# A change to a kernel

A Trainium2 kernel in raw Bass. Each change is traced through the code before it is run; then its result is given, and at the end why.

## The inputs

From the reference program:

~~~python
kernel_name = 'mk_audio_tower_d1_tok_audfeat512_r4_9cf363'
~~~

The reference program's inputs, by name, type and shape:

~~~text
x: float32 [64, 750, 2]
L0_tok_W: float32 [256, 128]
L0_tok_b: float32 [128]
L0_tok_gamma: float32 [128]
L0_tok_beta: float32 [128]
L0_attn_in_proj_w: float32 [384, 128]
L0_attn_in_proj_b: float32 [384]
L0_attn_out_proj_w: float32 [128, 128]
L0_attn_out_proj_b: float32 [128]
L0_attn_t: float32 [8]
L0_ffn_router_w: float32 [16, 128]
L0_ffn_gate_w: float32 [16, 128, 256]
L0_ffn_up_w: float32 [16, 128, 256]
L0_ffn_down_w: float32 [16, 256, 128]
~~~

## The kernel

This version passes the check below. Parts that the changes do not touch are left out, as marked.

~~~python
from contextlib import ExitStack
import numpy as np
import concourse.bass as bass
from concourse import mybir
F32 = mybir.dt.float32
U32 = mybir.dt.uint32
I32 = mybir.dt.int32
ALU = mybir.AluOpType
ACT = mybir.ActivationFunctionType
AX_X = mybir.AxisListType.X
P = 128
B = 64
S = 10
T = S // 2
D = 128
H = 8
DH = D // H
E = 16
F = 256
TOPK = 2
TOK = B * S
CHUNKS = S + 1
WROW = 2 * F + F
MAXB = TOK // P
NOV = (TOK * TOPK - E) // P
BLK = E + 1
ROWS = E * TOK
ROW = D + 2
NBUF = 4
FILL = 10
EPS_TOK = 1e-3
EPS_LN = 1e-5
FAR = -1e30
C_ID = 0
C_TRI = C_ID + P
C_ONE = C_TRI + P
C_HEAD = C_ONE + P
C_IOTA = C_HEAD + (2 * S - 1) * H
C_EBASE = C_IOTA + E
C_PAR = C_EBASE + E
C_DIST = C_PAR + P
C_HALF = C_DIST + T * S
C_THR = C_HALF + T
C_BLK = C_THR + MAXB - 1
C_DST = C_BLK + NOV
C_WQKV = C_DST + TOPK * T
C_WOUT = C_WQKV + 3 * D
C_WROUTE = C_WOUT + D
C_BQKV = C_WROUTE + E
C_END = C_BQKV + 3
def constants():
    p = np.arange(P)
    c = np.zeros((P, C_WQKV), np.float32)
    c[:, C_ID:C_ID + P] = np.eye(P)
    c[:, C_TRI:C_TRI + P] = p[:, None] < p[None, :]
    c[:, C_ONE:C_ONE + P] = 1.0
    c[:, C_HEAD + (S - 1) * H:C_HEAD + S * H] = (p[:, None] // DH == np.arange(H)[None, :]) * DH ** -0.5
    c[:, C_IOTA:C_IOTA + E] = np.arange(E)
    c[0, C_EBASE:C_EBASE + E] = np.arange(E) * TOK
    c[0:2, C_PAR:C_PAR + P] = np.arange(2)[:, None] == p[None, :] // B
    q = 2 * np.arange(T)[None, :, None] + np.arange(2)[:, None, None]
    c[0:2, C_DIST:C_DIST + T * S] = (-(q - np.arange(S)[None, None, :]) ** 2.0).reshape(2, T * S)
    c[:, C_HALF:C_HALF + T] = -0.5
    c[:, C_THR:C_THR + MAXB - 1] = P * np.arange(1, MAXB)
    c[:, C_BLK:C_BLK + NOV] = np.arange(NOV)
    dst = P * (TOPK * np.arange(T)[None, :] + np.arange(TOPK)[:, None])
    c[:, C_DST:C_WQKV] = dst.reshape(1, -1) + p[:, None]
    return c
def audio_tower(nc, first, rows_d, gb, t_head, table, expert_w, out):
    with ExitStack() as ctx:
        def sb(name, shape, dt=F32):
            return ctx.enter_context(nc.sbuf_tensor(name, shape, dt))
        def sem(name):
            return ctx.enter_context(nc.semaphore(name))
        ps = ctx.enter_context(nc.psum_tensor("ps", [P, 8, 512], F32))
# ... lines 76 to 80 left out
        zeros = sb("zeros", [P, P])
        gbo = sb("gbo", [P, 3, D])
        headT = sb("headT", [2, H])
        cst = sb("cst", [P, C_END])
# ... lines 85 to 112 left out
        h2 = sb("h2", [P, T, D])
        pay = sb("pay", [P, TOPK, T, ROW])
# ... lines 115 to 122 left out
        ed = sb("ed", [P, T])
        ed1 = sb("ed1", [P, T])
# ... lines 125 to 134 left out
        eob = sb("eob", [1, NOV])
        eor = sb("eor", [1, NOV])
        eor2 = sb("eor2", [1, NOV])
        ctl = sb("ctl", [1, 1 + 2 * NOV], I32)
        blank = sb("blank", [P, FILL, ROW])
        xs = sb("xs", [P, NBUF, ROW])
        meta = sb("meta", [P, BLK + NOV, 2])
        xsT = sb("xsT", [P, NBUF, P])
        sg = sb("sg", [P, NBUF, F])
        hid = sb("hid", [P, 2, F])
        hidT = sb("hidT", [P, 2, 2, P])
        ys = sb("ys", [P, NBUF, D])
        yi = sb("yi", [P, NBUF], U32)
        yb = sb("yb", [P, TOPK, T, D])
        acc = sb("acc", [P, T, D])
        fin = sb("fin", [P, T, D])
        disp = nc.dram_tensor("disp", [ROWS, ROW], F32).ap()
        ybuf = nc.dram_tensor("ybuf", [TOPK * TOK, D], F32).ap()
        in_first = sem("in_first")
        in_rows = sem("in_rows")
# ... lines 155 to 159 left out
        zeros_set = sem("zeros_set")
        ones_set = sem("ones_set")
        s_blank = sem("s_blank")
# ... lines 163 to 196 left out
        h2_ready = sem("h2_ready")
# ... lines 198 to 209 left out
        xs_over = sem("xs_over")
        xs_used = sem("xs_used")
# ... lines 212 to 214 left out
        sg_ready = sem("sg_ready")
        hid_ready = sem("hid_ready")
        hidT_ps = sem("hidT_ps")
        hidT_ready = sem("hidT_ready")
        y_ps = sem("y_ps")
        y_ready = sem("y_ready")
        y_taken = sem("y_taken")
        y_out = [sem(f"y_out{u}") for u in range(NBUF)]
        y_over = sem("y_over")
        over_done = sem("over_done")
        yb_in = [sem(f"yb_in{n}") for n in range(2)]
        fin_ready = sem("fin_ready")
        s_out = sem("s_out")
        ident = cst[:, C_ID:C_ID + P]
        outW = cst[:, C_WOUT:C_WOUT + D]
        routeW = cst[:, C_WROUTE:C_WROUTE + E]
        SCORES = (0, 4, 5, 6, 7)
        HEADS, ROUTE = 1, 2
        VALUES = 5
        IDLE = 7
        FREED = 3
        SENT = (0, 1, 2, 4, 8, TOPK * T)
        EARLY = 2
        GATE, ROWS_T, HID_T, RESULT = (0, 1, 3, 4), 5, 6, (7, 2)
        FIRST_ROWS = (5, 6, 7)
        HALVES = ((0, 3), (3, T))
        def products(engine, i, a=0, b=S):
            return engine.tensor_tensor(
                prod[:, i, a * P:b * P].rearrange("p (k r b) -> p k r b", k=b - a, r=2),
                qT[:, i * P:(i + 1) * P].rearrange("p (r b) -> p r b", r=2).unsqueeze(1)
                .broadcast_to([P, b - a, 2, B]),
                kT[:, a * B:b * B].rearrange("p (k b) -> p k b", k=b - a).unsqueeze(2)
                .broadcast_to([P, b - a, 2, B]), ALU.mult)
        def filled(t):
            return cst[:, C_EBASE:C_EBASE + E] if t == 0 else cum[:, t - 1, :]
        def weighted_values(engine, i):
            return engine.tensor_tensor(
                prodv[:, i % 2, :].rearrange("p (n d) -> p n d", d=DH),
                v[:, :].rearrange("p (n d) -> p n d", d=DH),
                pn[:, i % 2, :].unsqueeze(2).broadcast_to([P, S * H, DH]), ALU.mult)
        def twice(t):
            return (xnT[:, 2 * t:2 * t + 2, :, :],
                    ps[:, t, P:2 * P].rearrange("p (r b) -> p r b", r=2).unsqueeze(2).broadcast_to([P, 2, 2, B]))
        def stream_ps(t):
            return ps[:, SCORES[t], 3 * P:3 * P + D]
        block = ctx.enter_context(nc.Block())
        @block.sync
        def _(sp):
            sp.dma_start(xw[:, :], first).then_inc(in_first, 16)
            sp.dma_start(headT[:, :], t_head.partition_broadcast(2)).then_inc(in_head, 16)
            sp.wait_ge(s_blank, 2)
            sp.wait_ge(in_table, 16)
            sp.dma_start(disp.rearrange("(p n r) c -> p n (r c)", p=P, r=FILL),
                         blank[:, :, :].rearrange("p r c -> p (r c)").unsqueeze(1)
                         .broadcast_to([P, ROWS // P // FILL, FILL * ROW])).then_inc(s_filled, 16)
            for g in range(0, E, NBUF):
                sp.dma_start(expW[:, g * WROW:(g + NBUF) * WROW],
                             expert_w[:, g * WROW:(g + NBUF) * WROW]).then_inc(in_expert, 16)
            sp.wait_ge(s_disp, 16 * T * TOPK)
            for u in range(NBUF):
                sp.dma_start(xs[:, u, :], disp[u * TOK:u * TOK + P, :]).then_inc(xs_in[u], 16)
            with sp.Fori(1, E // NBUF) as g:
                for u in range(NBUF):
                    row = sp.snap((g * NBUF + u) * TOK)
                    sp.wait_ge(xs_used, g * NBUF + (u - NBUF + 1))
                    sp.dma_start(xs[:, u, :], disp[bass.ds(row, P), :]).then_inc(xs_in[u], 16)
            sp.wait_ge(ctl_ready, 1)
            n_over = sp.value_load(ctl[0:1, 0:1], min_val=0, max_val=NOV)
            row = sp.value_load(ctl[0:1, 1 + NOV:2 + NOV], min_val=0, max_val=ROWS // P - 1) * P
            sp.wait_ge(xs_used, E - NBUF + 1)
            sp.dma_start(xs[:, 0, :], disp[bass.ds(row, P), :]).then_inc(xs_in[0], 16)
            with sp.If(n_over > 1):
                with sp.Fori(1, NOV) as i:
                    with sp.If(i < n_over):
                        row = sp.snap(sp.value_load(ctl[0:1, bass.ds(i + (1 + NOV), 1)],
                                                    min_val=0, max_val=ROWS // P - 1) * P)
                        sp.wait_ge(y_ready, i + E)
                        sp.dma_start(xs[:, 0, :], disp[bass.ds(row, P), :]).then_inc(xs_over, 16)
                        sp.wait_ge(y_over, i * 16)
                        sp.sem_inc(over_done, 1)
            for u in range(NBUF):
                sp.wait_ge(y_out[u], 16 * (E // NBUF + (u == 0)))
            yv = ybuf.rearrange("(t j p) c -> j p t c", j=TOPK, p=P)
            for n in range(TOPK):
                sp.dma_start(yb[:, n, :, :], yv[n]).then_inc(yb_in[n], 16)
            sp.wait_ge(fin_ready, 1)
            sp.dma_start(out.rearrange("b (t r) d -> r b t d", r=2)[0], fin[0:B, :, :]).then_inc(s_out, 16)
            sp.wait_ge(s_out, 16 * 2)
        @block.gpsimd
        def _(pool):
            nc.gpsimd.memset(blank[:, :, :], 0.0).then_inc(s_blank, 1)
            pool.wait_ge(s_blank, 1)
            nc.gpsimd.memset(blank[:, :, D:D + 1], float(4 * TOPK * TOK)).then_inc(s_blank, 1)
            pool.wait_ge(in_table, 16)
            def power(n, a, b):
                pool.wait_ge(var_ready, n)
                nc.gpsimd.tensor_tensor(rstd[:, a:b], mve[:, a:b], cst[:, C_HALF + a:C_HALF + b],
                                        ALU.pow).then_inc(rstd_ready, 1)
            for n in range(4):
                power(1 + n, *HALVES[n % 2])
            pool.wait_ge(in_ln, 16)
            pool.wait_ge(h_ready, 2)
            nc.gpsimd.tensor_tensor(hb[:, :, :], h[:, :, :], gbo[:, 2, :].unsqueeze(1).broadcast_to([P, T, D]),
                                    ALU.add).then_inc(hb_ready, 1)
            pool.wait_ge(k_ready, 1)
            pool.wait_ge(q_ready, 1)
            for i in range(EARLY, T):
                products(nc.gpsimd, i).then_inc(prod_ready, 1)
            def weigh(i):
                pool.wait_ge(v_ready, 1)
                pool.wait_ge(pn_ready, i + 1)
                weighted_values(nc.gpsimd, i).then_inc(pv_ready, 1)
            def dispatch(t, j):
                if t == 0 and j == 0:
                    pool.wait_ge(s_filled, 16)
                pool.wait_ge(slot_ready, t + 1)
                pool.wait_ge(x2_ready, TOPK * t + j + 1)
                nc.gpsimd.indirect_dma_start(
                    out=disp, out_offset=bass.IndirectOffsetOnAxis(ap=slot[:, t, j:j + 1], axis=0),
                    in_=pay[:, j, t, :], in_offset=None).then_inc(s_disp, 16)
            def scale_and_shift(t):
                pool.wait_ge(stats_ready, t + 1)
                nc.gpsimd.tensor_scalar(mve[:, t:t + 1], mv[:, t, 1:2], EPS_LN, None, ALU.add).then_inc(pl, 1)
                pool.wait_ge(pl, 3 * t + 1)
                nc.gpsimd.tensor_tensor(rstd[:, t:t + 1], mve[:, t:t + 1], cst[:, C_HALF + t:C_HALF + t + 1],
                                        ALU.pow).then_inc(pl, 1)
                pool.wait_ge(pl, 3 * t + 2)
                nc.gpsimd.tensor_scalar(nmr[:, t:t + 1], mv[:, t, 0:1], rstd[:, t:t + 1], -1.0,
                                        ALU.mult, ALU.mult).then_inc(pl, 1)
                pool.wait_ge(pl, 3 * t + 3)
                pool.sem_inc(nmr_ready, 1)
            weigh(1)
            sent = 0
            for j in range(T + 1):
# ... lines 349 to 354 left out
                sent = SENT[j]
            def scatter(u, done):
                nc.gpsimd.indirect_dma_start(
                    out=ybuf, out_offset=bass.IndirectOffsetOnAxis(ap=yi[:, u:u + 1], axis=0),
                    in_=ys[:, u, :], in_offset=None, bounds_check=TOPK * TOK - 1,
                    oob_is_err=False).then_inc(done, 16)
            with pool.Fori(0, E // NBUF) as g:
                for u in range(NBUF):
                    pool.wait_ge(y_ready, g * NBUF + (u + 1))
                    pool.sem_inc(y_taken, 1)
                    scatter(u, y_out[u])
            pool.wait_ge(y_ready, BLK)
            scatter(0, y_out[0])
            n_over = pool.value_load(ctl[0:1, 0:1], min_val=0, max_val=NOV)
            with pool.If(n_over > 1):
                with pool.Fori(1, NOV) as i:
                    with pool.If(i < n_over):
                        pool.wait_ge(y_ready, i + BLK)
                        pool.sem_inc(y_taken, 1)
                        scatter(1, y_over)
        @block.scalar
        def _(act):
            act.wait_ge(tokB_clear, 1)
            act.dma_start(tokB[0:1, :], rows_d).then_inc(in_rows, 16)
            act.dma_start(gbo[:, :, :].rearrange("p a d -> p (a d)"), gb.partition_broadcast(P)).then_inc(in_ln, 16)
            act.dma_start(cst[:, :], table).then_inc(in_table, 16)
            act.wait_ge(ones_set, 1)
            nc.scalar.activation(actw[:, :], ones[0:1, 0:1], ACT.Exp)
            act.wait_ge(in_table, 16)
            for t in range(0, T, 2):
                act.wait_ge(xnT_ps, t + 1)
                nc.scalar.copy(*twice(t)).then_inc(xnT_even, 1)
            act.wait_ge(qk_ps, 1)
            nc.scalar.activation(kT[:, :], ps[:, 0:2, :].rearrange("p a b -> p (a b)")[:, 0:TOK],
                                 ACT.Identity, bias=cst[:, C_BQKV + 1:C_BQKV + 2]).then_inc(k_ready, 1)
            act.wait_ge(v_ps, 1)
            nc.scalar.copy(v[:, :], ps[:, VALUES:VALUES + 3, :].rearrange("p a b -> p (a b)")[:, 0:S * D]
                           ).then_inc(v_ready, 1)
            def exponent(i):
                act.wait_ge(sub_ready, i + 1)
                nc.scalar.activation(ex[:, i % 2, :], sc[:, i % 2, :], ACT.Exp).then_inc(exp_ready, 1)
            def take_scores(i):
                act.wait_ge(sT_ps, i + 1)
                nc.scalar.copy(sT[:, i, :], ps[0:S * H, SCORES[i], P:2 * P]).then_inc(sT_ready, 1)
            def normalised(t, n):
                act.wait_ge(nmr_ready, t + 1)
                nc.scalar.activation(pay[:, n, t, 0:D], stream_ps(t), ACT.Identity,
                                     bias=nmr[:, t:t + 1], scale=rstd[:, t:t + 1]).then_inc(x2_ready, 1)
# ... lines 403 to 406 left out
            for j in range(T + 1):
# ... lines 408 to 413 left out
                if j < T:
                    act.wait_ge(o_ps, j + 1)
                    nc.scalar.activation(oT[:, j, :], ps[:, HEADS, 0:P], ACT.Identity,
                                         bias=cst[:, C_BQKV + 2:C_BQKV + 3]).then_inc(oT_ready, 1)
                if j == 1:
                    exponent(3)
                if j >= 1:
                    act.wait_ge(x2T_ps, t + 1)
                    nc.scalar.copy(x2T[:, t, :], ps[:, ROUTE, 0:P]).then_inc(x2T_ready, 1)
                    normalised(t, 1)
                if j == 0:
# ... lines 425 to 427 left out
                if j >= 1:
                    act.wait_ge(top_ready, t + 1)
                    nc.scalar.activation(ed[:, t:t + 1], top[:, t, 0:1], ACT.Exp, bias=top[:, t, 1:2],
                                         scale=-1.0).then_inc(ed_ready, 1)
            nc.scalar.activation(actw[:, :], ones[0:1, 0:1], ACT.Silu)
            def take_rows(b, src, e, bank=ROWS_T):
                act.wait_ge(xsT_ps, e + 1)
                nc.scalar.copy(xsT[:, b, :], ps[:, bank, 0:P]).then_inc(xsT_ready, 1)
                nc.scalar.copy(meta[:, bass.ds(e, 1), :].rearrange("p a c -> p (a c)"),
                               xs[:, src, D:ROW]).then_inc(xs_used, 1)
            def silu(b, e):
                act.wait_ge(g_ps, e + 1)
                nc.scalar.activation(sg[:, b, :], ps[:, GATE[b], 0:F], ACT.Silu).then_inc(sg_ready, 1)
            AHEAD = 3
            for e in range(AHEAD):
                take_rows(e, e, e, FIRST_ROWS[e])
            with act.Fori(0, E // NBUF - 1) as g:
                for u in range(NBUF):
                    silu(u, g * NBUF + u)
                    take_rows((u + AHEAD) % NBUF, (u + AHEAD) % NBUF, g * NBUF + (u + AHEAD))
            for e in range(E - NBUF, BLK):
                silu(e % NBUF, e)
                if e + AHEAD < BLK:
                    take_rows((e + AHEAD) % NBUF, (e + AHEAD) % NBUF, e + AHEAD)
            n_over = act.value_load(ctl[0:1, 0:1], min_val=0, max_val=NOV)
            with act.If(n_over > 1):
                with act.Fori(1, NOV) as i:
                    with act.If(i < n_over):
                        take_rows(0, 0, i + E)
                        silu(0, i + E)
            act.wait_ge(fin_ready, 1)
            act.dma_start(out.rearrange("b (t r) d -> r b t d", r=2)[1], fin[B:P, :, :]).then_inc(s_out, 16)
        @block.vector
        def _(dve):
            count = [0]
            def mark(ins):
                count[0] += 1
                ins.then_inc(dv, 1)
                return count[0]
            def need(step):
                dve.wait_ge(dv, step)
            nc.vector.memset(tokB[:, :], 0.0).then_inc(tokB_clear, 1)
            nc.vector.memset(zeros[:, :], 0.0).then_inc(zeros_set, 1)
            nc.vector.memset(ones[:, :], 1.0).then_inc(ones_set, 1)
            nc.vector.memset(ctl[:, :], 0).then_inc(hid_ready, 1)
            dve.wait_ge(in_ln, 16)
            def centre(n, a, b):
# ... lines 475 to 483 left out
                need(aggregated)
                nc.vector.tensor_scalar(mve[:, a:b], mv[:, a:b, 1], EPS_TOK, None, ALU.add).then_inc(var_ready, 1)
                return mark(nc.vector.scalar_tensor_tensor(pg[:, b - 1, :], ps[:, b - 1, 0:D], mv[:, b - 1, 0:1],
                                                           gbo[:, 0, :], ALU.subtract, ALU.mult))
# ... lines 488 to 502 left out
            def normal(n, a, b):
                dve.wait_ge(rstd_ready, n)
                for t in range(a, b):
                    nc.vector.tensor_scalar(xn[:, t, :], h[:, t, :], mv[:, t, 0:1], rstd[:, t:t + 1],
                                            ALU.subtract, ALU.mult).then_inc(xn_ready, 1)
            (a0, b0), (a1, b1) = HALVES
            c0 = centre(1, a0, b0)
# ... lines 510 to 523 left out
            dve.wait_ge(in_table, 16)
            need(mark(nc.vector.tensor_tensor(
                bias[:, :, :].rearrange("r t (k h) -> r (t k) h", h=H),
                cst[0:2, C_DIST:C_DIST + T * S].unsqueeze(2).broadcast_to([2, T * S, H]),
                sig[:, 3, :].unsqueeze(1).broadcast_to([2, T * S, H]), ALU.mult)))
            nc.vector.tensor_scalar(bias[:, :, :], bias[:, :, :], FAR, None, ALU.max).then_inc(bias_ready, 1)
            nc.vector.tensor_copy(pay[:, :, :, D], cst[:, C_DST:C_WQKV].rearrange("p (j t) -> p j t", j=TOPK))
            dve.wait_ge(qk_ps, 2)
            nc.vector.tensor_scalar(qT[:, :], ps[:, 2:4, :].rearrange("p a b -> p (a b)")[:, 0:TOK],
                                    cst[:, C_BQKV:C_BQKV + 1], None, ALU.add).then_inc(q_ready, 1)
            dve.wait_ge(k_ready, 1)
            dve.wait_ge(q_ready, 1)
            for i in range(EARLY):
                for a in range(0, S, S // 2):
                    products(nc.vector, i, a, a + S // 2).then_inc(prod_first, 1)
            def minus_max(i):
                b = i % 2
                dve.wait_ge(scores_ps, i + 1)
                s = ps[:, SCORES[i], 0:S * H].rearrange("p (k h) -> p k h", h=H)
                need(mark(nc.vector.tensor_reduce(mx[:, b, :], s.rearrange("p k h -> p h k"), AX_X, ALU.max)))
                nc.vector.tensor_tensor(
                    sc[:, b, :].rearrange("p (k h) -> p k h", h=H), s,
                    mx[:, b, :].unsqueeze(1).broadcast_to([P, S, H]), ALU.subtract).then_inc(sub_ready, 1)
            def stream_stats(t):
                dve.wait_ge(a_ps, t + 1)
                need(mark(nc.vector.bn_stats(stats[:, t, :], stream_ps(t))))
                nc.vector.bn_aggr(mv[:, t, :], stats[:, t, :]).then_inc(stats_ready, 1)
            def softmax_and_slots(i, t):
# ... lines 552 to 556 left out
                    b = i % 2
                    dve.wait_ge(exp_ready, i + 1)
                    total = mark(nc.vector.tensor_reduce(den[:, b, :], ex[:, b, :].rearrange("p (k h) -> p h k", h=H),
                                                         AX_X, ALU.add))
                if place:
                    need(one)
                    best = mark(nc.vector.reciprocal(pay[:, 0, t, D + 1:ROW], ed1[:, t:t + 1]))
                    dve.wait_ge(rank_ps, t + 1)
                    picked = mark(nc.vector.tensor_tensor(
                        spick[:, t, :, :], oh[:, t, :, :],
                        ps[:, SCORES[t], 2 * P:2 * P + E].unsqueeze(1).broadcast_to([P, TOPK, E]), ALU.mult))
                if soft:
                    need(total)
                    inverse = mark(nc.vector.reciprocal(rden[:, b, :], den[:, b, :]))
                if place:
                    need(best)
                    mark(nc.vector.tensor_tensor(pay[:, 1, t, D + 1:ROW], ed[:, t:t + 1], pay[:, 0, t, D + 1:ROW],
                                                 ALU.mult))
                    need(picked)
                    row = mark(nc.vector.tensor_reduce(slotf[:, t, :], spick[:, t, :, :], AX_X, ALU.add))
                if soft:
                    need(inverse)
                    nc.vector.tensor_tensor(
                        pn[:, b, :].rearrange("p (k h) -> p k h", h=H),
                        ex[:, b, :].rearrange("p (k h) -> p k h", h=H),
                        rden[:, b, :].unsqueeze(1).broadcast_to([P, S, H]), ALU.mult).then_inc(pn_ready, 1)
                if place:
                    mark(nc.vector.tensor_tensor(cum[:, t, :], filled(t), mask[:, t, :], ALU.add))
                    need(row)
                    nc.vector.tensor_copy(slot[:, t, :], slotf[:, t, :]).then_inc(slot_ready, 1)
            def weigh(i):
                dve.wait_ge(v_ready, 1)
                dve.wait_ge(pn_ready, i + 1)
                return mark(weighted_values(nc.vector, i))
            def sum_keys(i):
                nc.vector.tensor_reduce(osum[:, i % 2, :], prodv[:, i % 2, :].rearrange("p (k c) -> p c k", k=S),
                                        AX_X, ALU.add).then_inc(osum_ready, 1)
            def route(i):
                dve.wait_ge(lg_ps, i + 1)
                lg = ps[:, ROUTE, P:P + E]
                nc.vector.max(top[:, i, :], lg).then_inc(top_ready, 1)
                dve.wait_ge(top_ready, i + 1)
                need(mark(nc.vector.max_index(topi[:, i, :], top[:, i, :], lg)))
                need(mark(nc.vector.tensor_copy(idxf[:, i, :], topi[:, i, 0:TOPK])))
                need(mark(nc.vector.tensor_tensor(
                    oh[:, i, :, :], cst[:, C_IOTA:C_IOTA + E].unsqueeze(1).broadcast_to([P, TOPK, E]),
                    idxf[:, i, :].unsqueeze(2).broadcast_to([P, TOPK, E]), ALU.is_equal)))
                nc.vector.tensor_tensor(mask[:, i, :], oh[:, i, 0, :], oh[:, i, 1, :], ALU.add).then_inc(mask_ready, 1)
# ... lines 605 to 655 left out
            def gated(b, e):
                dve.wait_ge(sg_ready, e + 1)
                nc.vector.tensor_tensor(hid[:, b % 2, :], sg[:, b, :], ps[:, GATE[b], F:2 * F],
                                        ALU.mult).then_inc(hid_ready, 1)
            def take_hidden(b, e):
                dve.wait_ge(hidT_ps, e + 1)
                nc.vector.tensor_copy(hidT[:, b, :, :].rearrange("p c s -> p (c s)"),
                                      ps[:, HID_T, 0:F]).then_inc(hidT_ready, 1)
            def result(b, u, e):
                dve.wait_ge(y_ps, e + 1)
                nc.vector.tensor_copy(yi[:, u:u + 1], meta[:, bass.ds(e, 1), 0:1].rearrange("p a c -> p (a c)"))
                nc.vector.tensor_scalar(ys[:, u, :], ps[:, RESULT[b], 0:D],
                                        meta[:, bass.ds(e, 1), 1:2].rearrange("p a c -> p (a c)"), None,
                                        ALU.mult).then_inc(y_ready, 1)
            gated(0, 0)
            for e in range(NBUF + 1):
                gated((e + 1) % NBUF, e + 1)
                take_hidden(e % 2, e)
                if e >= 1:
                    result((e - 1) % 2, (e - 1) % NBUF, e - 1)
            def later(k, e):
                if not (isinstance(e, int) and e + 1 >= BLK):
                    gated((k + 2) % NBUF, e + 1)
                take_hidden((k + 1) % 2, e)
                dve.wait_ge(y_out[k], (e - (k + 1)) * (16 // NBUF))
                result(k % 2, k, e - 1)
            with dve.Fori(1, E // NBUF - 1) as g:
                for k in range(NBUF):
                    later(k, g * NBUF + (k + 1))
            for k in range(NBUF):
                later(k, E - NBUF + 1 + k)
            dve.wait_ge(y_out[0], 16 * (E // NBUF))
            result(0, 0, E)
            n_over = dve.value_load(ctl[0:1, 0:1], min_val=0, max_val=NOV)
            dve.wait_ge(y_out[1], 16 * (E // NBUF))
            with dve.If(n_over > 1):
                with dve.Fori(1, NOV) as i:
                    with dve.If(i < n_over):
                        gated(0, i + E)
                        take_hidden(0, i + E)
                        result(0, 1, i + E)
            dve.wait_ge(h2_ready, T)
            dve.wait_ge(yb_in[0], 16)
            need(mark(nc.vector.tensor_tensor(acc[:, :, :], h2[:, :, :], yb[:, 0, :, :], ALU.add)))
            dve.wait_ge(yb_in[1], 16)
            nc.vector.tensor_tensor(fin[:, :, :], acc[:, :, :], yb[:, 1, :, :], ALU.add).then_inc(fin_ready, 1)
        @block.tensor
        def _(pe):
            mm = nc.tensor.matmul
            def keep_clock(n, bank=IDLE):
                for _ in range(n):
                    mm(ps[:, bank, 0:P], zeros[:, :], zeros[:, :], start=True, stop=True)
            pe.wait_ge(zeros_set, 1)
            keep_clock(8)
            pe.wait_ge(in_rows, 16)
            pe.wait_ge(ones_set, 1)
            pe.wait_ge(in_first, 16)
            for t in range(T):
                mm(ps[:, t, 0:D], ones[:, :], tokB[:, :], start=True, stop=False)
                for c in range(2):
                    a = (2 * t + c) * B
                    last = mm(ps[:, t, 0:D], xT[:, a:a + P], tokW[:, c, :], start=False, stop=(c == 1))
                last.then_inc(proj_ps, 1)
            keep_clock(24)
            pe.wait_ge(in_table, 16)
# ... lines 721 to 723 left out
            def values(k):
                return mm(ps[:, VALUES + k // 4, (k % 4) * D:(k % 4 + 1) * D],
                          xnT[:, k, :, :].rearrange("p r b -> p (r b)"),
                          cst[:, C_WQKV + 2 * D:C_WQKV + 3 * D], start=True, stop=True)
# ... lines 728 to 754 left out
            def scores_T(i):
                pe.wait_ge(sT_ready, i + 1)
                nc.tensor.transpose(ps[:, SCORES[i], 0:S * H], sT[:, i, :],
                                    cst[0:S * H, C_ID:C_ID + S * H]).then_inc(scores_ps, 1)
            def heads_T(i):
                pe.wait_ge(osum_ready, i + 1)
                nc.tensor.transpose(ps[:, HEADS, 0:P], osum[:, i % 2, :], ident).then_inc(o_ps, 1)
            def stream(i):
                if i == 0:
                    pe.wait_ge(hb_ready, 1)
                pe.wait_ge(sub_ready, i + 1)
                mm(stream_ps(i), ident, hb[:, i, :], start=True, stop=False)
            def project(i):
                pe.wait_ge(oT_ready, i + 1)
                mm(stream_ps(i), oT[:, i, :], outW, start=False, stop=True).then_inc(a_ps, 1)
            def normal_T(i):
                pe.wait_ge(x2_ready, TOPK * i + 1)
                nc.tensor.transpose(ps[:, ROUTE, 0:P], pay[:, 0, i, 0:D], ident).then_inc(x2T_ps, 1)
            def logits(i):
                pe.wait_ge(x2T_ready, i + 1)
                mm(ps[:, ROUTE, P:P + E], x2T[:, i, :], routeW, start=True, stop=True).then_inc(lg_ps, 1)
            def first_rows(i):
                if i >= 1:
                    pe.wait_ge(slot_ready, i)
                pe.wait_ge(x2_ready, TOPK * (i + 1))
                mm(ps[:, SCORES[i], 2 * P:2 * P + E], cst[:, C_ONE:C_ONE + P], filled(i), start=True, stop=False)
            def ranks(i):
                o = ps[:, SCORES[i], 2 * P:2 * P + E]
                pe.wait_ge(mask_ready, i + 1)
                mm(o, cst[:, C_TRI:C_TRI + P], mask[:, i, :], start=False, stop=True).then_inc(rank_ps, 1)
# ... lines 785 to 827 left out
            mm(ps[:, ROUTE, P + 2 * E:P + 3 * E], cst[:, C_ONE:C_ONE + P], filled(T),
               start=True, stop=True).then_inc(cnt_ps, 1)
            keep_clock(16)
            pe.wait_ge(in_expert, 16 * (E // NBUF))
            def rows_T(src, e, landed, count, bank=ROWS_T):
                pe.wait_ge(landed, count)
                nc.tensor.transpose(ps[:, bank, 0:P], xs[:, src, 0:D], ident).then_inc(xsT_ps, 1)
            def gate_up(b, e, w):
                pe.wait_ge(xsT_ready, e + 1)
                mm(ps[:, GATE[b], :], xsT[:, b, :], expW[:, bass.ds(w * WROW, 2 * F)],
                   start=True, stop=True).then_inc(g_ps, 1)
            def hidden_T(b, e):
                pe.wait_ge(hid_ready, e + 2)
                for c in range(2):
                    last = nc.tensor.transpose(ps[:, HID_T, c * P:(c + 1) * P],
                                               hid[:, b, c * P:(c + 1) * P], ident)
                last.then_inc(hidT_ps, 1)
            def down(b, e, w):
                pe.wait_ge(hidT_ready, e + 1)
                for c in range(2):
                    last = mm(ps[:, RESULT[b], 0:D], hidT[:, b, c, :],
                              expW[:, bass.ds(w * WROW + (2 * F + c * D), D)], start=(c == 0), stop=(c == 1))
                last.then_inc(y_ps, 1)
            def step(r, e):
                in_loop = not isinstance(e, int)
                n = r + 3
                if in_loop or e + 3 < BLK:
                    pe.wait_ge(xsT_ready, e + 3)
                    rows_T(n % NBUF, e + 3, xs_in[n % NBUF], (e - r) * (16 // NBUF) + 16 * (n // NBUF + 1))
                if in_loop or e + 2 < BLK:
                    if in_loop or e >= 1:
                        pe.wait_ge(hid_ready, e)
                    gate_up((r + 2) % NBUF, e + 2, e + 2 if in_loop or e + 2 < E else owner0)
                if in_loop or e >= 1:
                    pe.wait_ge(hidT_ready, e)
                hidden_T(r % 2, e)
                if in_loop or e >= 1:
                    down((r + 1) % 2, e - 1, e - 1)
# ... lines 866 to 874 left out
            step((E - 3) % NBUF, E - 3)
            pe.wait_ge(ctl_ready, 1)
            n_over = pe.value_load(ctl[0:1, 0:1], min_val=0, max_val=NOV)
            owner0 = pe.value_load(ctl[0:1, 1:2], min_val=0, max_val=E - 1)
            for e in range(E - 2, BLK):
                step(e % NBUF, e)
            down(0, E, owner0)
            with pe.If(n_over > 1):
                with pe.Fori(1, NOV) as i:
                    with pe.If(i < n_over):
                        owner = pe.value_load(ctl[0:1, bass.ds(i + 1, 1)], min_val=0, max_val=E - 1)
                        rows_T(0, i + E, xs_over, i * 16)
                        gate_up(0, i + E, owner)
                        hidden_T(0, i + E)
                        down(0, i + E, owner)
_ARGS = ["first", "rows", "gb", "t_head", "table", "expert_w"]
def kernel(x, L0_tok_W, L0_tok_b, L0_tok_gamma, L0_tok_beta, L0_attn_in_proj_w, L0_attn_in_proj_b,
           L0_attn_out_proj_w, L0_attn_out_proj_b, L0_attn_t, L0_ffn_router_w, L0_ffn_gate_w,
           L0_ffn_up_w, L0_ffn_down_w):
    import numpy as _np
    import concourse.bacc as _bacc
    from concourse import mybir as _mybir
    from concourse.bass_utils import run_bass_kernel_spmd as _run
    a = _np.ascontiguousarray
    xf = _np.asarray(x).reshape(B, -1)[:, :CHUNKS * P]
    ex = [a(_np.asarray(L0_ffn_gate_w).transpose(1, 0, 2)),
          a(_np.asarray(L0_ffn_up_w).transpose(1, 0, 2)),
          a(_np.asarray(L0_ffn_down_w).reshape(E, 2, P, D).transpose(2, 0, 1, 3).reshape(P, E, 2 * D))]
    inb = _np.asarray(L0_attn_in_proj_b)
    x_t = xf.reshape(B, CHUNKS, P).transpose(2, 1, 0).reshape(P, CHUNKS * B)
    tok_w = _np.asarray(L0_tok_W).reshape(2, P, D).transpose(1, 0, 2).reshape(P, 2 * D)
    data = {
        "first": _np.concatenate([x_t, tok_w], axis=1),
        "rows": _np.asarray(L0_tok_b).reshape(1, D),
        "gb": _np.concatenate([_np.asarray(v) for v in (L0_tok_gamma, L0_tok_beta, L0_attn_out_proj_b)]),
        "t_head": _np.asarray(L0_attn_t),
        "table": _np.concatenate([constants(), _np.asarray(L0_attn_in_proj_w).T, _np.asarray(L0_attn_out_proj_w).T,
                                  _np.asarray(L0_ffn_router_w).T, inb.reshape(3, D).T], axis=1),
        "expert_w": _np.concatenate(ex, axis=2).reshape(P, E * WROW),
    }
    nc = _bacc.Bacc("TRN2", target_bir_lowering=False, num_devices=1)
    arrays, args = {}, []
    for name in _ARGS:
        v = a(data[name])
        arrays[name + "_dram"] = v
        args.append(nc.dram_tensor(name + "_dram", v.shape, _mybir.dt.from_np(v.dtype), kind="ExternalInput").ap())
    out = nc.dram_tensor("out_dram", (B, S, D), _mybir.dt.float32, kind="ExternalOutput").ap()
    audio_tower(nc, *args, out)
    r = _run(nc, [arrays], core_ids=[0])
    return r.results[0]["out_dram"]
~~~

## The check

Each version is built for the chip and then run in the instruction-level simulator with its race detector on. The run must end, and the outputs must be finite and agree with the reference within bounds. A version can fail by a data race, a semaphore race, a deadlock, NaN or inf, wrong values, a read of memory that it has not written, or a refusal by the build. The simulator fills memory that was never written with NaN and refuses most reads of bytes that still belong to an earlier tile. The race detector takes semaphore waits and drains, with what follows from them, as order. Queue order serves between TensorE's matmuls and transposes, except in the row-tile case below; on another engine it does not order a compute instruction's write after an earlier compute instruction's read, whatever the distance. It also counts as data races, when nothing orders them, two engines on one PSUM bank and 32-partition quadrant, reads included; two matmuls from different row tiles of one tiling mode into one bank and quadrant; and two Pool instructions in which different Q7 cores both read or both write the same 16 partitions, the cores being counted from each operand's start partition. A wait on an engine's compute instruction covers its earlier compute instructions. Most reads of SBUF or PSUM bytes last written under another tensor's name are refused, padding included.

## Change 1, to the kernel above

~~~diff
--- before.py
+++ after.py
@@ -25,7 +25,8 @@
 NOV = (TOK * TOPK - E) // P
 BLK = E + 1
 ROWS = E * TOK
-ROW = D + 2
+ROW = D + 3
+TAIL = 4
 NBUF = 4
 FILL = 10
 EPS_TOK = 1e-3
@@ -43,7 +44,8 @@
 C_THR = C_HALF + T
 C_BLK = C_THR + MAXB - 1
 C_DST = C_BLK + NOV
-C_WQKV = C_DST + TOPK * T
+C_TOK = C_DST + TOPK * T
+C_WQKV = C_TOK + T
 C_WOUT = C_WQKV + 3 * D
 C_WROUTE = C_WOUT + D
 C_BQKV = C_WROUTE + E
@@ -63,10 +65,11 @@
     c[:, C_HALF:C_HALF + T] = -0.5
     c[:, C_THR:C_THR + MAXB - 1] = P * np.arange(1, MAXB)
     c[:, C_BLK:C_BLK + NOV] = np.arange(NOV)
-    dst = P * (TOPK * np.arange(T)[None, :] + np.arange(TOPK)[:, None])
-    c[:, C_DST:C_WQKV] = dst.reshape(1, -1) + p[:, None]
+    dst = TOPK * np.arange(T)[None, :] + np.arange(TOPK)[:, None]
+    c[:, C_DST:C_TOK] = dst.reshape(1, -1) + TOPK * T * p[:, None]
+    c[:, C_TOK:C_WQKV] = P * np.arange(T)[None, :] + p[:, None]
     return c
-def audio_tower(nc, first, rows_d, gb, t_head, table, expert_w, out):
+def audio_tower(nc, first, rows_d, gb, t_head, table, toks, expert_w, out):
     with ExitStack() as ctx:
         def sb(name, shape, dt=F32):
             return ctx.enter_context(nc.sbuf_tensor(name, shape, dt))
@@ -138,14 +141,17 @@
         ctl = sb("ctl", [1, 1 + 2 * NOV], I32)
         blank = sb("blank", [P, FILL, ROW])
         xs = sb("xs", [P, NBUF, ROW])
-        meta = sb("meta", [P, BLK + NOV, 2])
+        meta = sb("meta", [P, BLK + NOV, 3])
         xsT = sb("xsT", [P, NBUF, P])
         sg = sb("sg", [P, NBUF, F])
         hid = sb("hid", [P, 2, F])
         hidT = sb("hidT", [P, 2, 2, P])
         ys = sb("ys", [P, NBUF, D])
         yi = sb("yi", [P, NBUF], U32)
-        yb = sb("yb", [P, TOPK, T, D])
+        yb = sb("yb", [P, T, TOPK, D])
+        iota = sb("iota", [P, TOK])
+        comb = sb("comb", [P, TAIL, TOK])
+        yt = sb("yt", [P, TAIL, D])
         acc = sb("acc", [P, T, D])
         fin = sb("fin", [P, T, D])
         disp = nc.dram_tensor("disp", [ROWS, ROW], F32).ap()
@@ -218,10 +224,11 @@
         hidT_ready = sem("hidT_ready")
         y_ps = sem("y_ps")
         y_ready = sem("y_ready")
-        y_taken = sem("y_taken")
         y_out = [sem(f"y_out{u}") for u in range(NBUF)]
-        y_over = sem("y_over")
-        over_done = sem("over_done")
+        in_toks = sem("in_toks")
+        comb_ready = sem("comb_ready")
+        yt_ready = sem("yt_ready")
+        comb_ps = sem("comb_ps")
         yb_in = [sem(f"yb_in{n}") for n in range(2)]
         fin_ready = sem("fin_ready")
         s_out = sem("s_out")
@@ -238,6 +245,7 @@
         GATE, ROWS_T, HID_T, RESULT = (0, 1, 3, 4), 5, 6, (7, 2)
         FIRST_ROWS = (5, 6, 7)
         HALVES = ((0, 3), (3, T))
+        SENT_Y = BLK - TAIL
         def products(engine, i, a=0, b=S):
             return engine.tensor_tensor(
                 prod[:, i, a * P:b * P].rearrange("p (k r b) -> p k r b", k=b - a, r=2),
@@ -257,6 +265,9 @@
                     ps[:, t, P:2 * P].rearrange("p (r b) -> p r b", r=2).unsqueeze(2).broadcast_to([P, 2, 2, B]))
         def stream_ps(t):
             return ps[:, SCORES[t], 3 * P:3 * P + D]
+        OVER_ROWS = 3
+        def combined(t):
+            return ps[:, (1, 5)[t // 4], (t % 4) * D:(t % 4 + 1) * D]
         block = ctx.enter_context(nc.Block())
         @block.sync
         def _(sp):
@@ -270,6 +281,7 @@
             for g in range(0, E, NBUF):
                 sp.dma_start(expW[:, g * WROW:(g + NBUF) * WROW],
                              expert_w[:, g * WROW:(g + NBUF) * WROW]).then_inc(in_expert, 16)
+            sp.dma_start(iota[:, :], toks.partition_broadcast(P)).then_inc(in_toks, 16)
             sp.wait_ge(s_disp, 16 * T * TOPK)
             for u in range(NBUF):
                 sp.dma_start(xs[:, u, :], disp[u * TOK:u * TOK + P, :]).then_inc(xs_in[u], 16)
@@ -283,20 +295,18 @@
             row = sp.value_load(ctl[0:1, 1 + NOV:2 + NOV], min_val=0, max_val=ROWS // P - 1) * P
             sp.wait_ge(xs_used, E - NBUF + 1)
             sp.dma_start(xs[:, 0, :], disp[bass.ds(row, P), :]).then_inc(xs_in[0], 16)
+            for u in range(NBUF):
+                sp.wait_ge(y_out[u], 16 * (SENT_Y // NBUF + (u < SENT_Y % NBUF)))
+            yv = ybuf.rearrange("(p t j) c -> p t j c", p=P, j=TOPK)
+            for n, (a, b) in enumerate(HALVES):
+                sp.dma_start(yb[:, a:b, :, :], yv[:, a:b, :, :]).then_inc(yb_in[n], 16)
             with sp.If(n_over > 1):
                 with sp.Fori(1, NOV) as i:
                     with sp.If(i < n_over):
                         row = sp.snap(sp.value_load(ctl[0:1, bass.ds(i + (1 + NOV), 1)],
                                                     min_val=0, max_val=ROWS // P - 1) * P)
-                        sp.wait_ge(y_ready, i + E)
+                        sp.wait_ge(comb_ps, i + (TAIL - 1))
                         sp.dma_start(xs[:, 0, :], disp[bass.ds(row, P), :]).then_inc(xs_over, 16)
-                        sp.wait_ge(y_over, i * 16)
-                        sp.sem_inc(over_done, 1)
-            for u in range(NBUF):
-                sp.wait_ge(y_out[u], 16 * (E // NBUF + (u == 0)))
-            yv = ybuf.rearrange("(t j p) c -> j p t c", j=TOPK, p=P)
-            for n in range(TOPK):
-                sp.dma_start(yb[:, n, :, :], yv[n]).then_inc(yb_in[n], 16)
             sp.wait_ge(fin_ready, 1)
             sp.dma_start(out.rearrange("b (t r) d -> r b t d", r=2)[0], fin[0:B, :, :]).then_inc(s_out, 16)
             sp.wait_ge(s_out, 16 * 2)
@@ -304,7 +314,7 @@
         def _(pool):
             nc.gpsimd.memset(blank[:, :, :], 0.0).then_inc(s_blank, 1)
             pool.wait_ge(s_blank, 1)
-            nc.gpsimd.memset(blank[:, :, D:D + 1], float(4 * TOPK * TOK)).then_inc(s_blank, 1)
+            nc.gpsimd.memset(blank[:, :, D:ROW], float(4 * TOPK * TOK)).then_inc(s_blank, 1)
             pool.wait_ge(in_table, 16)
             def power(n, a, b):
                 pool.wait_ge(var_ready, n)
@@ -358,20 +368,13 @@
                     out=ybuf, out_offset=bass.IndirectOffsetOnAxis(ap=yi[:, u:u + 1], axis=0),
                     in_=ys[:, u, :], in_offset=None, bounds_check=TOPK * TOK - 1,
                     oob_is_err=False).then_inc(done, 16)
-            with pool.Fori(0, E // NBUF) as g:
+            with pool.Fori(0, SENT_Y // NBUF) as g:
                 for u in range(NBUF):
                     pool.wait_ge(y_ready, g * NBUF + (u + 1))
-                    pool.sem_inc(y_taken, 1)
                     scatter(u, y_out[u])
-            pool.wait_ge(y_ready, BLK)
-            scatter(0, y_out[0])
-            n_over = pool.value_load(ctl[0:1, 0:1], min_val=0, max_val=NOV)
-            with pool.If(n_over > 1):
-                with pool.Fori(1, NOV) as i:
-                    with pool.If(i < n_over):
-                        pool.wait_ge(y_ready, i + BLK)
-                        pool.sem_inc(y_taken, 1)
-                        scatter(1, y_over)
+            for e in range(SENT_Y // NBUF * NBUF, SENT_Y):
+                pool.wait_ge(y_ready, e + 1)
+                scatter(e % NBUF, y_out[e % NBUF])
         @block.scalar
         def _(act):
             act.wait_ge(tokB_clear, 1)
@@ -438,6 +441,9 @@
             def silu(b, e):
                 act.wait_ge(g_ps, e + 1)
                 nc.scalar.activation(sg[:, b, :], ps[:, GATE[b], 0:F], ACT.Silu).then_inc(sg_ready, 1)
+            def take_result(b, n, e):
+                act.wait_ge(y_ps, e + 1)
+                nc.scalar.copy(yt[:, n, :], ps[:, RESULT[b], 0:D]).then_inc(yt_ready, 1)
             AHEAD = 3
             for e in range(AHEAD):
                 take_rows(e, e, e, FIRST_ROWS[e])
@@ -449,12 +455,17 @@
                 silu(e % NBUF, e)
                 if e + AHEAD < BLK:
                     take_rows((e + AHEAD) % NBUF, (e + AHEAD) % NBUF, e + AHEAD)
+                if e - 2 >= SENT_Y:
+                    take_result(e % 2, e - 2 - SENT_Y, e - 2)
+            for e in range(BLK - 2, BLK):
+                take_result(e % 2, e - SENT_Y, e)
             n_over = act.value_load(ctl[0:1, 0:1], min_val=0, max_val=NOV)
             with act.If(n_over > 1):
                 with act.Fori(1, NOV) as i:
                     with act.If(i < n_over):
-                        take_rows(0, 0, i + E)
+                        take_rows(0, 0, i + E, OVER_ROWS)
                         silu(0, i + E)
+                        take_result(0, 0, i + E)
             act.wait_ge(fin_ready, 1)
             act.dma_start(out.rearrange("b (t r) d -> r b t d", r=2)[1], fin[B:P, :, :]).then_inc(s_out, 16)
         @block.vector
@@ -527,7 +538,8 @@
                 cst[0:2, C_DIST:C_DIST + T * S].unsqueeze(2).broadcast_to([2, T * S, H]),
                 sig[:, 3, :].unsqueeze(1).broadcast_to([2, T * S, H]), ALU.mult)))
             nc.vector.tensor_scalar(bias[:, :, :], bias[:, :, :], FAR, None, ALU.max).then_inc(bias_ready, 1)
-            nc.vector.tensor_copy(pay[:, :, :, D], cst[:, C_DST:C_WQKV].rearrange("p (j t) -> p j t", j=TOPK))
+            nc.vector.tensor_copy(pay[:, :, :, D], cst[:, C_DST:C_TOK].rearrange("p (j t) -> p j t", j=TOPK))
+            nc.vector.tensor_copy(pay[:, :, :, D + 2], cst[:, C_TOK:C_WQKV].unsqueeze(1).broadcast_to([P, TOPK, T]))
             dve.wait_ge(qk_ps, 2)
             nc.vector.tensor_scalar(qT[:, :], ps[:, 2:4, :].rearrange("p a b -> p (a b)")[:, 0:TOK],
                                     cst[:, C_BQKV:C_BQKV + 1], None, ALU.add).then_inc(q_ready, 1)
@@ -560,7 +572,7 @@
                                                          AX_X, ALU.add))
                 if place:
                     need(one)
-                    best = mark(nc.vector.reciprocal(pay[:, 0, t, D + 1:ROW], ed1[:, t:t + 1]))
+                    best = mark(nc.vector.reciprocal(pay[:, 0, t, D + 1:D + 2], ed1[:, t:t + 1]))
                     dve.wait_ge(rank_ps, t + 1)
                     picked = mark(nc.vector.tensor_tensor(
                         spick[:, t, :, :], oh[:, t, :, :],
@@ -570,7 +582,7 @@
                     inverse = mark(nc.vector.reciprocal(rden[:, b, :], den[:, b, :]))
                 if place:
                     need(best)
-                    mark(nc.vector.tensor_tensor(pay[:, 1, t, D + 1:ROW], ed[:, t:t + 1], pay[:, 0, t, D + 1:ROW],
+                    mark(nc.vector.tensor_tensor(pay[:, 1, t, D + 1:D + 2], ed[:, t:t + 1], pay[:, 0, t, D + 1:D + 2],
                                                  ALU.mult))
                     need(picked)
                     row = mark(nc.vector.tensor_reduce(slotf[:, t, :], spick[:, t, :, :], AX_X, ALU.add))
@@ -673,10 +685,19 @@
                 take_hidden(e % 2, e)
                 if e >= 1:
                     result((e - 1) % 2, (e - 1) % NBUF, e - 1)
+            def spread(n, e):
+                dve.wait_ge(xs_used, e + 1)
+                dve.wait_ge(in_toks, 16)
+                m = meta[:, bass.ds(e, 1), :].rearrange("p a c -> p (a c)")
+                nc.vector.tensor_scalar(comb[:, n, :], iota[:, :], m[:, 2:3], m[:, 1:2],
+                                        ALU.is_equal, ALU.mult).then_inc(comb_ready, 1)
             def later(k, e):
                 if not (isinstance(e, int) and e + 1 >= BLK):
                     gated((k + 2) % NBUF, e + 1)
                 take_hidden((k + 1) % 2, e)
+                if isinstance(e, int) and e - 1 >= SENT_Y:
+                    spread(e - 1 - SENT_Y, e - 1)
+                    return
                 dve.wait_ge(y_out[k], (e - (k + 1)) * (16 // NBUF))
                 result(k % 2, k, e - 1)
             with dve.Fori(1, E // NBUF - 1) as g:
@@ -684,21 +705,25 @@
                     later(k, g * NBUF + (k + 1))
             for k in range(NBUF):
                 later(k, E - NBUF + 1 + k)
-            dve.wait_ge(y_out[0], 16 * (E // NBUF))
-            result(0, 0, E)
+            spread(E - SENT_Y, E)
+            dve.wait_ge(h2_ready, T)
+            for n, (a, b) in enumerate(HALVES):
+                dve.wait_ge(yb_in[n], 16)
+                need(mark(nc.vector.tensor_tensor(acc[:, a:b, :], h2[:, a:b, :], yb[:, a:b, 0, :], ALU.add)))
+                summed = mark(nc.vector.tensor_tensor(acc[:, a:b, :], acc[:, a:b, :], yb[:, a:b, 1, :], ALU.add))
+            dve.wait_ge(comb_ps, TAIL)
             n_over = dve.value_load(ctl[0:1, 0:1], min_val=0, max_val=NOV)
-            dve.wait_ge(y_out[1], 16 * (E // NBUF))
             with dve.If(n_over > 1):
                 with dve.Fori(1, NOV) as i:
                     with dve.If(i < n_over):
                         gated(0, i + E)
                         take_hidden(0, i + E)
-                        result(0, 1, i + E)
-            dve.wait_ge(h2_ready, T)
-            dve.wait_ge(yb_in[0], 16)
-            need(mark(nc.vector.tensor_tensor(acc[:, :, :], h2[:, :, :], yb[:, 0, :, :], ALU.add)))
-            dve.wait_ge(yb_in[1], 16)
-            nc.vector.tensor_tensor(fin[:, :, :], acc[:, :, :], yb[:, 1, :, :], ALU.add).then_inc(fin_ready, 1)
+                        spread(0, i + E)
+                        dve.wait_ge(comb_ps, i + TAIL)
+            need(summed)
+            nc.vector.tensor_tensor(fin[:, 0:4, :], acc[:, 0:4, :],
+                                    ps[:, 1, :].rearrange("p (t d) -> p t d", t=4), ALU.add)
+            nc.vector.tensor_tensor(fin[:, 4, :], acc[:, 4, :], combined(4), ALU.add).then_inc(fin_ready, 1)
         @block.tensor
         def _(pe):
             mm = nc.tensor.matmul
@@ -848,6 +873,13 @@
                     last = mm(ps[:, RESULT[b], 0:D], hidT[:, b, c, :],
                               expW[:, bass.ds(w * WROW + (2 * F + c * D), D)], start=(c == 0), stop=(c == 1))
                 last.then_inc(y_ps, 1)
+            def combine(n, made, first=False):
+                pe.wait_ge(yt_ready, made)
+                pe.wait_ge(comb_ready, made)
+                for t in range(T):
+                    last = mm(combined(t), comb[:, n, t * P:(t + 1) * P], yt[:, n, :], start=first and t % 4 == 0,
+                              stop=True, skip_group_check=True)
+                last.then_inc(comb_ps, 1)
             def step(r, e):
                 in_loop = not isinstance(e, int)
                 n = r + 3
@@ -878,16 +910,21 @@
             owner0 = pe.value_load(ctl[0:1, 1:2], min_val=0, max_val=E - 1)
             for e in range(E - 2, BLK):
                 step(e % NBUF, e)
+                if e - 2 >= SENT_Y:
+                    combine(e - 2 - SENT_Y, e - 1 - SENT_Y, e - 2 == SENT_Y)
             down(0, E, owner0)
+            for n in range(TAIL - 2, TAIL):
+                combine(n, n + 1)
             with pe.If(n_over > 1):
                 with pe.Fori(1, NOV) as i:
                     with pe.If(i < n_over):
                         owner = pe.value_load(ctl[0:1, bass.ds(i + 1, 1)], min_val=0, max_val=E - 1)
-                        rows_T(0, i + E, xs_over, i * 16)
+                        rows_T(0, i + E, xs_over, i * 16, OVER_ROWS)
                         gate_up(0, i + E, owner)
                         hidden_T(0, i + E)
                         down(0, i + E, owner)
-_ARGS = ["first", "rows", "gb", "t_head", "table", "expert_w"]
+                        combine(0, i + TAIL)
+_ARGS = ["first", "rows", "gb", "t_head", "table", "toks", "expert_w"]
 def kernel(x, L0_tok_W, L0_tok_b, L0_tok_gamma, L0_tok_beta, L0_attn_in_proj_w, L0_attn_in_proj_b,
            L0_attn_out_proj_w, L0_attn_out_proj_b, L0_attn_t, L0_ffn_router_w, L0_ffn_gate_w,
            L0_ffn_up_w, L0_ffn_down_w):
@@ -910,6 +947,7 @@
         "t_head": _np.asarray(L0_attn_t),
         "table": _np.concatenate([constants(), _np.asarray(L0_attn_in_proj_w).T, _np.asarray(L0_attn_out_proj_w).T,
                                   _np.asarray(L0_ffn_router_w).T, inb.reshape(3, D).T], axis=1),
+        "toks": _np.arange(TOK, dtype=_np.float32),
         "expert_w": _np.concatenate(ex, axis=2).reshape(P, E * WROW),
     }
     nc = _bacc.Bacc("TRN2", target_bir_lowering=False, num_devices=1)
~~~

### Trace

1. The hunks, in order.
- `ROW` becomes D+3 = 131 and `TAIL = 4` is new. The table gains `C_TOK` (T columns), and the values at `C_DST` become 10p+2t+j.
- `meta` has 3 columns. `yb` is [P, T, TOPK, D]. New tensors are `iota` [P,640], `comb` [P,4,640] and `yt` [P,4,128].
- Semaphores `y_taken`, `y_over` and `over_done` go. `in_toks`, `comb_ready`, `yt_ready` and `comb_ps` come.
- `SENT_Y` = 17-4 = 13, `OVER_ROWS` = 3, and `combined(t)` is in bank 1 (t 0..3) or bank 5 (t 4).
- SP: loads `iota`, reads `ybuf` before the overflow loop, and gates overflow on `comb_ps`.
- Pool: `blank` columns D..130 get 5120, and only blocks 0..12 are scattered.
- ACT: `take_result` copies a RESULT bank into `yt`.
- DVE: the token column goes into `pay`, the reciprocal slices narrow, `spread` is new, and the final sum is in halves and then adds PSUM.
- PE: `combine` is new, and overflow rows go to bank 3.
- Host: `toks` is added.

2. Row layout. `pay` has 131 columns: stream, D = destination, D+1 = weight, D+2 = token. The new DVE copy writes `pay[:, :, :, D + 2]` as [P,2,5] from `cst` broadcast to [P,2,5]. `dispatch` waits `slot_ready`, a later DVE increment, which covers it. The reciprocal now targets D+1:D+2, one column. `disp` is viewed as 128 partitions × 8 repeats × 10 rows, and 10240/128/10 = 8, so it still divides.

3. Blank rows. Their weight is now 5120 instead of 0. Is something multiplied by it? The stream is 0, so the gate product is 0 and y is 0, hence 0·5120 = 0 in `result`. In `spread` the token 5120 matches no entry of 0..639, so its row of `comb` is 0. Both are finite.

4. Result counts. The DVE prologue gives results 0..3. The loop with g = 1, 2 has e = 5..12 and gives results 4..11. The tail k=0 has e=13 and e-1=12 < 13, so it gives result 12 after `wait_ge(y_out[0], 12*4)` = 48. k=1..3 give spreads 13, 14, 15, then `spread(3, 16)`. So `y_ready` ends at 13. Pool runs g = 0, 1, 2 (12 scatters) and then e=12, waiting for 13. The totals are `y_out[0]` = 64 and the others 48. SP waits 16*(3+(u<1)) = 64, 48, 48, 48. The counts agree.

5. Could the tail deadlock? ACT runs silu(15), which needs `g_ps` 16 from step(13), then take_result(13), which needs `y_ps` 14 from step(14). PE after step(15) waits `yt_ready` 1 and `comb_ready` 1. The latter is DVE's spread at e=14, after gated(15) and take_hidden(14), neither of which needs the combine. Step(16) needs `hid_ready` 18, hence silu(16). Its `g_ps` 17 came from step(14), and ACT reaches it after take_result(13). There is no cycle.

6. RESULT banks. down(15) reuses the bank read by take_result(13), and combine(0) has already waited `yt_ready` 1. down(16) reuses that of take_result(14), and combine(1) after step(16) waited 2. down(14) follows result(12), because its `hidT_ready` 15 is a later DVE instruction. These are ordered across engines.

7. Are banks 1 and 5 free at combine(0)? Bank 1 is GATE[1], last used by e=13. gated(13) precedes spread(13) on DVE, and silu(13) precedes take_result(13) on ACT. Both increments are awaited. Bank 5 is last read by take_rows(16), which ACT issues at e=13, before that result. The later gates are 14 in bank 3, 15 in bank 4 and 16 in bank 0.

8. Accumulation. In combine(0), t=0 starts bank 1 and clears its bits; t=1..3 write disjoint columns with clear bits and overwrite; t=4 starts bank 5. Later combines have start False and add. This is the idiom that the Trainium skill's PSUM page gives for groups sharing a bank: only the first issued matmul clears, and the columns are disjoint. The operand `comb[:, n, t*P:(t+1)*P]` is source row × token, so its transpose times `yt` lands on the token's partition. C_TOK = 128t+p matches.

9. Overflow, i=1: SP waits `comb_ps` 4 and then loads `xs[:, 0]`. rows_T waits `xs_over` 16 and writes bank 3, whose gate(14) readers finished before. spread(0,17) waits `xs_used` 18, and DVE has waited `comb_ps` 4, so `comb[:,0]` is free. take_result(17) writes `yt[:,0]` after `y_ps` 18, which covers the PE's earlier combine. At the end DVE waits i+TAIL = 5. For i=2, SP waits 5 and the counts advance alike. With i = 8 the last meta index is 24 < 26.

10. Block 16 is combined even when `n_over` is 0. The lines filling `ctl` are left out. Whether the selected row would then be blank cannot be settled here.

11. Final sums. The in-place `acc` add is behind `need(mark(...))` and the PSUM add behind `need(summed)`. `fin_ready` sits on the last DVE write and covers the earlier one. The DVE PSUM reads follow `comb_ps`. `ybuf` is viewed as (p t j), matching 10p+2t+j.

12. Who writes every row of `ybuf` before SP reads it? The read takes all of it: `yv = ybuf.rearrange("(p t j) c -> p t j c", ...)` over both `HALVES`, 1280 rows. The only printed writer is `scatter`. In the old code it ran for all 16 experts, block 16 and every further overflow block. Each (token, choice) pair has one destination, so all 1280 rows were written. The new code scatters blocks 0..12 only.

13. Does something cover the rest? A token whose first or second choice is expert 13, 14 or 15 has row 10p+2t+j delivered only through `comb` and `yt`. The same holds for a token past the first 128 of any expert. `result` is not called for those blocks, and no scatter follows. The disp fill targets `disp`, not `ybuf`. SP's whole block is printed and holds no fill of `ybuf`. The diff adds none anywhere, and the former code had no need for one, as its scatters reached every row.

14. Consequence. Token X with choices 3 and 14 has its second row unwritten. SP copies fill into `yb[:, t, 1, :]`, and `acc = acc + yb[..., 1, :]` becomes NaN. The correct PSUM contribution is then added to a NaN in `fin`. The overlap with experts 13..15 depends on routing, but with 640 tokens choosing two of 16 experts an empty set is not credible. A blank row's out-of-range destination 5120 writes nothing, so it cannot fill the gap either.

15. Remaining operands. `spread` is a one-tensor SBUF tensor_scalar with two fp32 [P,1] scalars, which is legal on VectorE. `iota` is awaited through `in_toks` 16. The growth is about 15 KB; the total cannot be formed with allocations left out.

16. Weighing. Semaphore counts, PSUM bank reuse and buffer reuse close, and block 16's selection stays unseen. The fault met on every schedule is the full read of `ybuf` after partial scatters. Never-written memory holds NaN, so the forecast is NaN at the DVE adds or in the output. A direct complaint about the unwritten read is the nearest alternative.

Verdict before the run: it produces NaN or inf (chance of passing: 5 in 100).

### Result

The version produced NaN or inf.

~~~text
NonfiniteError: ybuf has 16128 nan elements, 16.40625%
~~~

## Trying a fix

Steps 12 to 14 found this. The 16128 NaN elements are 126 rows of `ybuf`; 16.40625% makes the whole 98304 elements, the 768 rows of the first `HALVES` read. The repair must write zeros to all rows before any `scatter`, because PSUM already carries the unscattered results.

~~~diff
--- before.py
+++ after.py
@@ -227,4 +227,5 @@
         y_out = [sem(f"y_out{u}") for u in range(NBUF)]
         in_toks = sem("in_toks")
+        y_filled = sem("y_filled")
         comb_ready = sem("comb_ready")
         yt_ready = sem("yt_ready")
@@ -283,4 +284,7 @@
                              expert_w[:, g * WROW:(g + NBUF) * WROW]).then_inc(in_expert, 16)
             sp.dma_start(iota[:, :], toks.partition_broadcast(P)).then_inc(in_toks, 16)
+            sp.wait_ge(zeros_set, 1)
+            sp.dma_start(ybuf.rearrange("(p n) c -> p n c", p=P),
+                         zeros[:, :].unsqueeze(1).broadcast_to([P, TOPK * TOK // P, D])).then_inc(y_filled, 16)
             sp.wait_ge(s_disp, 16 * T * TOPK)
             for u in range(NBUF):
@@ -369,4 +373,5 @@
                     in_=ys[:, u, :], in_offset=None, bounds_check=TOPK * TOK - 1,
                     oob_is_err=False).then_inc(done, 16)
+            pool.wait_ge(y_filled, 16)
             with pool.Fori(0, SENT_Y // NBUF) as g:
                 for u in range(NBUF):
~~~

The fill covers 128 × 10 = 1280 rows. Pool waits `y_filled` 16 before its first scatter, and the `y_out` waits carry that order to SP's reads, so unscattered rows add zero. No SBUF is added, only one semaphore. The risk left is block 16: if the left-out lines select a real block when nothing overflows, its rows would be added twice, where the old scatter merely repeated them. That is the main doubt. Chance of passing: 84 in 100.

The patched version passed the check.

The run confirms that zeroing `ybuf` before the scatters removes the NaN and that the outputs agree; the patched version was not run on a chip. This cures the fault: unscattered rows now add zero. It gives up nothing of the change, but adds a write of 1280 rows and makes `scatter` wait for it. The forecast's doubt over block 16 did not show, though whether this input overflows, and which row the left-out lines select, stay unseen.

## Why change 1 failed

The rule comes from the check: never-written memory is NaN, and a full read needs every row written first. In the former code every destination was scattered before SP's read, so no fill was needed.

A chip would be exposed too. The code adds whatever DRAM holds in those rows to `acc`, so the output is wrong, even if finite, unless they happen to hold zeros (not run).

The trace in hindsight. Steps 12 and 13 decided it, and what they count holds. Step 14 carries the NaN on through "`acc = acc + yb[..., 1, :]` becomes NaN". That arithmetic holds, but the report names `ybuf`, and its size matches SP's first copy, so the run likely stopped before the add. Step 16's main forecast, "NaN at the DVE adds or in the output", placed it too late; its alternative, a complaint about the unwritten read, is nearer.

Step 14 also judged from routing that rows would be left empty, and the result settles this. Step 10 left block 16 open because the lines that fill `ctl` are left out; the patched version keeps the combine of block 16 and passed, so it did no harm in that run, though those lines stay unseen.

To carry over. When some producers of a scattered DRAM buffer are moved to another path while the consumer still reads the whole buffer, count the rows still written against the rows read, and look for an initial fill ordered before the scatters.
